# Macaron block: mixture-of-experts, multi-head attention, then a second mixture-of-experts

A Trainium2 kernel in raw Bass, and a series of changes to it. Each change is traced through the code, then its result is given.

The kernel loops over two sequences of 1024 tokens, and every engine runs its own instruction stream, ordered against the others only by counted semaphores. PE multiplies operands split into high and low parts into PSUM; ACT does copies, exponentials and high-part splits; DVE does low-part splits and PSUM evacuation; Pool adds terms and stores the output; SP issues the loads. Small PE results pass through a numbered queue of PSUM banks: `aux_full` counts units that PE has filled, `aux_drained` counts units that DVE has emptied, and `NUMBER` gives each attention unit its place. Attention runs as 64 steps with three places each, and the expert layers run as pairs of weight tiles through two `gu_raw` slots.

## The inputs

The reference program's inputs, by name, type and shape:

~~~text
L0_attn_x: float32 [2, 1024, 512]
L0_attn_w_qkv: float32 [1536, 512]
L0_attn_w_out: float32 [512, 512]
L0_attn_b_out: float32 [512]
L0_ffn_gate_up_proj: float32 [8, 704, 512]
L0_ffn_down_proj: float32 [8, 512, 352]
L0_ffn_router_w: float32 [8, 512]
~~~

## The kernel

This version passes the check below. Parts that the changes do not touch are left out, as marked.

~~~python
from contextlib import ExitStack, contextmanager
import concourse.bass as bass
from concourse import mybir
ALU = mybir.AluOpType
ACT = mybir.ActivationFunctionType
AX = mybir.AxisListType
F32 = mybir.dt.float32
F32R = mybir.dt.float32r
P = 128
BANK = 512
class Count:
    def __init__(self, seq, per_seq, credit=0):
        self.base, self.per_seq, self.n = seq * per_seq + credit, per_seq, 0
    def next(self, k=1):
        self.n += k
        return self.base + self.n
    def now(self):
        return self.base + self.n
    def ago(self, k):
        return self.base + (self.n - k)
@contextmanager
def looped(i, times, per_turn):
    before = [(c, c.base, c.n) for c in per_turn]
    for c, k in per_turn.items():
        c.base = c.base + i * k
    yield
    for c, base, n in before:
        assert c.n - n == per_turn[c], (c.n - n, per_turn[c])
        c.base, c.n = base, n + per_turn[c] * times
def macaron_block(nc, x, w_gu, w_dn, w_router, w_qk, w_v, w_out, b_out, expert_rows, key_blocks, out):
    D = x.shape[1]
    KC = D // P
    SEQS = 2
    TOK = x.shape[0] // SEQS
    TT = TOK // P
    HALVES = TOK // BANK
    TPH = TT // HALVES
    NE = w_router.shape[2]
    PAIRS = w_dn.shape[0]
    TILES = 2 * PAIRS
    HEADS, DH = 16, 32
    HG = P // DH
    GROUPS = HEADS // HG
    STACK = 3 * DH
    SCALE = float(DH) ** -0.5
    EPS = 1e-5
    LOOP_PAIRS = (PAIRS - 3) // 2
    assert TILES * P == expert_rows.shape[1] and PAIRS == 3 + 2 * LOOP_PAIRS and HALVES == 2
    A_UNITS = HG * (TT * HALVES + HALVES)
    MOE_AUX = TT + HALVES + 1 + HALVES + TILES * HALVES
    FINISH = GROUPS * HALVES * (1 + TT)
    ATT_AUX = GROUPS * (2 * HALVES + A_UNITS + HALVES) + FINISH
    AUX = 2 * MOE_AUX + TT + ATT_AUX
    GU = 2 * TILES * HALVES
    DN = 2 * PAIRS * TT + TT
    ST = GROUPS * HALVES * TT * 2
    STEPS = GROUPS * HALVES * TT
    STEP_LINKS = 3 * (7 + TT) + 2 * 9 + GROUPS * 2 * HALVES + HEADS * 2 + GROUPS * HALVES * 2 + 2
    assert AUX % 2 == 0 and DN % 2 == 0
    with ExitStack() as ctx:
        def sb(where, name, shape, dt=F32):
            return where.enter_context(nc.sbuf_tensor(name, shape, dt))
        def sem(name):
            return ctx.enter_context(nc.semaphore(name))
# ... lines 65 to 143 left out
        gu_ps = ctx.enter_context(nc.psum_tensor("gu_ps", [P, 4, BANK], F32))
        aux_ps = ctx.enter_context(nc.psum_tensor("aux_ps", [P, 2, BANK], F32))
        dn_ps = ctx.enter_context(nc.psum_tensor("dn_ps", [P, 2, BANK], F32))
# ... lines 147 to 175 left out
        below_ready, max_ready = sem("below_ready"), sem("max_ready")
        inv_ready = sem("inv_ready")
        sums_drained = sem("sums_drained")
        w_ready, outT_ready = sem("w_ready"), sem("outT_ready")
        aux_full, gate_full, up_full, dn_full = sem("aux_full"), sem("gate_full"), sem("up_full"), sem("dn_full")
        scores_full, out_full, v_full = sem("scores_full"), sem("out_full"), sem("v_full")
        probs_used = sem("probs_used")
        x_rows = x.rearrange("(s t p) d -> s p t d", s=SEQS, p=P)
        out_rows = out.rearrange("(s t p) d -> s p t d", s=SEQS, p=P)
        WO_STEP = (GROUPS - 1) * HALVES * TT + 1
        SPLIT_STEP = 5
        INVERT_STEP = [TT - 1, 2]
        V_AHEAD = 2
        PROJ = [(0, 0), (1, 0), (0, 1), (1, 1)]
        PROJ_STEP = {(0, 0): TT - 1, (1, 0): TT + TPH - 1, (0, 1): 2 * TT - 1, (1, 1): 2 * TT - 1}
        FIRST_STEP = 3
        def queue_bank(k):
            if MOE_AUX + TT <= k < MOE_AUX + TT + ATT_AUX:
                return gu_ps[:, 2 + k % 4, :] if k % 4 < 2 else aux_ps[:, k % 4 - 2, :]
            return aux_ps[:, k % 2, :]
        A_GAP = 4
        def a_units():
            units = []
            for h in range(HG):
                for k in range(TT * HALVES):
                    if h and k == A_GAP:
                        units += [("row", h - 1, n) for n in range(HALVES)]
                    units.append(("scores", h, k // HALVES, k % HALVES))
            return units + [("row", HG - 1, n) for n in range(HALVES)]
        def attention_steps():
            steps = [[[], [], []] for _ in range(STEPS + 1)]
            for g in range(GROUPS):
                at = g * HALVES * TT
                steps[at + 1][0] += [("beta", g, n) for n in range(HALVES)]
                if g + 1 < GROUPS:
                    units = a_units()
                    places = [(st, pl) for st in range(FIRST_STEP, HALVES * TT - 1) for pl in range(3)]
                    for k, (st, pl) in enumerate(places):
                        steps[at + st][pl] += units[len(units) * k // len(places):len(units) * (k + 1) // len(places)]
                if g + 2 < GROUPS:
                    for part, n in PROJ:
                        steps[at + PROJ_STEP[part, n]][2].append(("proj", g + 2, part, n))
            for half in range(GROUPS * HALVES - 1):
                for j in range(TT):
                    steps[(half + 1) * TT + 1 + j][0 if j else 1] += ([("sum", half)] if j == 0 else []) + [("block", half, j)]
            return steps
        def last_units():
            half = GROUPS * HALVES - 1
            return [("sum", half)] + [("block", half, j) for j in range(TT)]
        def first_units():
            units = [("v", t) for t in range(TPH)] + [("proj", 0, part, n) for part, n in PROJ]
            units += [("v", t) for t in range(TPH, TPH + V_AHEAD)]
            rest = [("v", t) for t in range(TPH + V_AHEAD, TT)] + [("proj", 1, part, n) for part, n in PROJ]
            maxima = [("A", 0, u) for u in a_units()]
            for k, u in enumerate(rest):
                units += maxima[len(maxima) * k // len(rest):len(maxima) * (k + 1) // len(rest)]
                units.append(u)
            return units
        def all_units():
            order = [u for u in first_units() if u[0] != "v"]
            for st, places in enumerate(attention_steps()):
                for u in sum(places, []):
                    order.append(("A", st // (HALVES * TT) + 1, u) if u[0] in ("scores", "row") else u)
            return order + last_units()
        NUMBER = {u: k for k, u in enumerate(all_units())}
        assert len(NUMBER) == ATT_AUX
        UNIT_DMAS = 16 * 3 * HG
        STACKED = GROUPS - 1
        HEAD_DMAS = 16 * 3 * 2
        def first_slot(part, lo, n):
            return (part * 2 + lo) * HALVES + n
        block = ctx.enter_context(nc.Block())
        @block.sync
        def _(sp):
            sp.dma_start(router_raw[:], w_router).then_inc(const_in, 16)
            sp.dma_start(key_rows[STACK:STACK + 2 * TT, :], key_blocks).then_inc(const_in, 16)
            def load_sel():
                sp.dma_start(sel_all[:].rearrange("e j r -> e (j r)"), expert_rows).then_inc(sel_in, 16)
            load_sel()
            with sp.Fori(0, SEQS) as seq:
# ... lines 256 to 268 left out
                for n in range(HALVES):
                    tiles = slice(n * TPH, (n + 1) * TPH)
                    sp.dma_start(x_first[:, tiles, :], x_rows[seq][:, tiles, :]).then_inc(x_in[n], 16)
                load_moe()
                sp.wait_ge(gu_hi_done, hi_c.now() + 2)
                sp.wait_ge(gu_lo_done, lo_c.now() + 2)
                sp.dma_start(gu_raw[:].rearrange("p a d -> p (a d)"), w_v).then_inc(attn_w_in, 16)
                before_units = drained_c.next(MOE_AUX + TT)
                for g in range(GROUPS):
                    if g == 0:
                        sp.wait_ge(aux_drained, before_units)
                        sp.dma_start(first_out[:, 0, :], b_out.partition_broadcast(P)).then_inc(bias_in, 16)
                    else:
                        sp.wait_ge(aux_drained, before_units + (NUMBER[("proj", g - 1) + PROJ[-1]] + 1))
                    sp.dma_start(qk_raw[:].rearrange("p a c f -> p (a c f)"), w_qk[g]).then_inc(qk_w_in, 16)
                    if g == 1:
# ... lines 285 to 291 left out
                    for k, (part, n) in enumerate(PROJ if g else []):
                        sp.wait_ge(aux_drained, before_units + (NUMBER[("proj", g, part, n)] + 1))
                        for r in range(3):
                            src = qkT_lo if r == 2 - part else qkT_hi
                            for h in range(HG):
                                sp.dma_start((kst if part else qst)[g % 2][r * DH:(r + 1) * DH, h, n * BANK:(n + 1) * BANK].bitcast(F32),
                                             src[h * DH:(h + 1) * DH, k % 2, :].bitcast(F32)).then_inc(stack_in[k], 16)
                sp.dma_start(wo_raw[:].rearrange("p c d -> p (c d)"), w_out).then_inc(attn_w_in, 16)
                sp.wait_ge(probs_used, seq * STEPS + (2 + STEPS))
# ... lines 301 to 305 left out
        def _(pool):
# ... lines 307 to 313 left out
            with pool.Fori(0, SEQS) as seq:
                drained_c = Count(seq, AUX, 2)
                drained_c.next(MOE_AUX + TT)
                pool.wait_ge(bias_in, seq * 16 + 16)
                pool.wait_ge(aux_drained, drained_c.now())
                for t in range(TT):
                    nc.gpsimd.tensor_tensor(x_sb[:, t, :], x_sb[:, t, :], first_out[:, 0, :], ALU.add).then_inc(bias_added, 1)
                first = drained_c.now()
                for half in range(GROUPS * HALVES):
                    last = half == GROUPS * HALVES - 1
                    for j in range(1, TT):
                        pool.wait_ge(aux_drained, first + (NUMBER[("block", half, j)] + 1))
                        if half or j > 1:
                            pool.wait_ge(terms_added, seq * (GROUPS * HALVES * (TT - 1)) + (half * (TT - 1) + j - 1))
# ... lines 328 to 335 left out
                for n in range(HALVES):
                    pool.wait_ge(dn_drained, seq * DN + (2 + DN - (HALVES - 1 - n) * TPH))
                    tiles = slice(n * TPH, (n + 1) * TPH)
                    pool.dma_start(out_rows[seq][:, tiles, :], x_sb[:, tiles, :]).then_inc(x_out[n], 16)
                for n in range(HALVES):
                    pool.wait_ge(x_out[n], (seq + 1) * 16)
                pool.sem_inc(x_free, 1)
        @block.scalar
        def _(act):
# ... lines 345 to 351 left out
            with act.Fori(0, SEQS) as seq:
# ... lines 353 to 363 left out
                def load_table(function):
                    nc.scalar.activation(table_out[:], ident[:, 0:1], function)
                def layer_norm(src, router=False):
                    load_table(ACT.Sqrt)
                    act.wait_ge(var_ready, var_c.next())
                    nc.scalar.activation(ln[:, 1, :], ln[:, 0, :], ACT.Sqrt).then_inc(std_ready, 1)
                    act.wait_ge(ln_ready, ln_c.next())
                    for t in range(TT):
                        if t >= 2:
                            act.wait_ge(aux_full, full_c.next(2 if router and t - 2 == TPH else 1))
                        nc.scalar.activation(h_sb[:, t % 2, :], src[:, t, :], ACT.Identity,
                                             scale=ln[:, 4, t:t + 1], bias=ln[:, 5, t:t + 1]).then_inc(h_ready, 1)
                    full_c.next(2)
                def split_gu(s, j):
                    act.wait_ge(gu_in[s], gin_c[s].next() * 16)
                    nc.scalar.activation(sel[:, s, :], sel_all[:, bass.ds(j, 1), :], ACT.Copy)
                    nc.scalar.activation(gu_hi[:, s, :], gu_raw[:, s, :], ACT.Copy).then_inc(gu_hi_done, 1)
                def split_dn(s0):
                    act.wait_ge(dn_in, din_c.next() * 16)
                    nc.scalar.activation(dn_hi[:, s0:s0 + 2, :], dn_raw[:], ACT.Copy).then_inc(dn_hi_done, 1)
                def pair(p, split_next, first=False, s0=None):
                    s0 = s0 if s0 is not None else 2 * (p % 2)
                    if not first:
                        act.wait_ge(dn_full, dn_c.now())
                    if not (first and s0 == 0):
                        split_dn(s0)
                    for s in range(2):
# ... lines 391 to 395 left out
                        if split_next:
                            act.wait_ge(up_full, up_c.now())
                            if first and s0 == 0:
                                act.wait_ge(acts_done, up_c.now() + 2)
                            split_gu(s, p * 2 + 2 + s)
                def moe(src, split_v):
                    act.wait_ge(sel_in, seq * 16 + (16 if split_v else 32))
                    split_gu(0, 0)
# ... lines 404 to 419 left out
                    pair(PAIRS - 1, False)
                    act.wait_ge(up_full, up_c.now())
                    if split_v:
                        act.wait_ge(attn_w_in, seq * 32 + 16)
                        nc.scalar.activation(gu_hi[:], gu_raw[:], ACT.Copy).then_inc(attn_w_hi, 1)
                    dn_c.next(2 * TT)
                moe(x_first, True)
                full_c.n = MOE_AUX
                layer_norm(x_sb)
                drained_c.next(MOE_AUX + TT)
                def ones_for_max(slot):
                    for h in range(HG):
                        nc.scalar.activation(kst[slot][STACK:STACK + 2 * TT, h, :].rearrange("r (j k) -> r j k", k=P),
                                             key_rows[STACK:STACK + 2 * TT, :].unsqueeze(2).to_broadcast([2 * TT, TT, P]),
                                             ACT.Copy).then_inc(ones_in_stack, 1)
                def split_qk(g):
                    act.wait_ge(qk_w_in, qin_c.next() * 16)
                    nc.scalar.activation(qk_hi[:], qk_raw[:], ACT.Copy).then_inc(qk_w_hi, 1)
                split_qk(0)
                act.wait_ge(aux_drained, drained_c.now())
                ones_for_max(0)
                nc.scalar.activation(beta[:].rearrange("p t h d -> p (t h d)"), hT_hi[:].rearrange("p c t -> p (c t)")[:, 0:TT * P],
                                     ACT.Copy, scale=0.0).then_inc(beta_zero, 1)
                act.wait_ge(beta_zero, seq + 1)
                def blocks_beta(h):
                    act.wait_ge(below_ready, below_c.next())
                    nc.scalar.activation(beta[:, :, h, 0:TT], below_max[:], ACT.Exp, scale=SCALE).then_inc(beta_ready, 1)
                def copy_block(step):
                    half, j = divmod(step, TT)
                    act.wait_ge(out_full, out_c.next())
                    if half:
                        act.wait_ge(aux_drained, drained_c.base + (drained_c.n + NUMBER[("block", half - 1, j)] + 1))
                    nc.scalar.activation(block_out[:, j, :], dn_ps[:, 0, :], ACT.Copy).then_inc(out_copied, 1)
                for u in first_units():
                    if u[0] == "v":
                        act.wait_ge(v_full, seq * TT + (u[1] + 1))
                        nc.scalar.activation(v_sb[:, u[1], :], gu_ps[:, u[1] % 2, :], ACT.Copy).then_inc(v_drained, 1)
                    if u == ("v", TT - 1):
                        ones_for_max(1)
                    if u == ("v", TPH):
                        split_qk(1)
                    if u[0] == "A" and u[2][0] == "row" and u[2][2] == 0:
                        blocks_beta(u[2][1])
                for step, places in enumerate(attention_steps()):
                    if step < STEPS:
                        for pr in range(2):
                            act.wait_ge(scores_full, scores_c.next())
                            if pr == 0:
                                act.wait_ge(probs_used, used_c.next())
                            nc.scalar.activation(probsT[:, step % 2, 2 * pr:2 * pr + 2, :],
                                                 gu_ps[:, 0:2, :], ACT.Exp, scale=SCALE).then_inc(probs_ready, 1)
                            if pr == 0 and step:
                                copy_block(step - 1)
                    else:
                        copy_block(step - 1)
                    for u in sum(places, []):
                        if u[0] == "row" and u[2] == 0:
                            blocks_beta(u[1])
                    g = step // (HALVES * TT)
                    if step == g * HALVES * TT + SPLIT_STEP and g + 2 < GROUPS:
                        split_qk(g + 2)
                    if step == WO_STEP:
                        act.wait_ge(attn_w_in, seq * 32 + 32)
                        for quarter in stack_in:
                            act.wait_ge(quarter, (seq + 1) * (STACKED * UNIT_DMAS))
                        nc.scalar.activation(wo_hi[:], wo_raw[:], ACT.Copy).then_inc(attn_w_hi, 1)
                dn_c.next(TT)
                full_c.n = AUX - MOE_AUX
# ... lines 488 to 490 left out
        def _(dve):
# ... lines 492 to 512 left out
            with dve.Fori(0, SEQS) as seq:
# ... lines 514 to 521 left out
                def link(ins):
                    ins.then_inc(dve_step, 1)
                    dve.wait_ge(dve_step, step_c.next())
                def aux_unit():
                    bank = queue_bank(full_c.n)
                    dve.wait_ge(aux_full, full_c.next())
                    drained_c.next()
                    return bank
                def layer_norm(before_std=None, router=False):
                    v.tensor_tensor(moments[:, 0, :], stats[:, :, 1], stats[:, :, 4], ALU.add)
                    v.tensor_tensor(moments[:, 1, :], stats[:, :, 1], stats[:, :, 4], ALU.subtract)
                    link(v.tensor_tensor(moments[:, 2, :], stats[:, :, 2], stats[:, :, 5], ALU.add))
                    v.tensor_scalar(moments[:, 3, :], moments[:, 2, :], 1.0 / D, EPS, ALU.mult, ALU.add)
                    link(v.scalar_tensor_tensor(out=moments[:, 4, :], in0=moments[:, 1, :], scalar=0.25,
                                                in1=moments[:, 1, :], op0=ALU.mult, op1=ALU.mult))
                    v.tensor_tensor(ln[:, 0, :], moments[:, 3, :], moments[:, 4, :], ALU.add).then_inc(var_ready, 1)
                    if before_std:
                        before_std()
                    dve.wait_ge(std_ready, std_c.next())
                    link(v.reciprocal(ln[:, 2, :], ln[:, 1, :]))
                    link(v.tensor_tensor(ln[:, 3, :], ln[:, 2, :], ln[:, 2, :], ALU.mult))
                    link(v.scalar_tensor_tensor(out=ln[:, 3, :], in0=ln[:, 3, :], scalar=-0.5, in1=ln[:, 0, :],
                                                op0=ALU.mult, op1=ALU.mult))
                    link(v.scalar_tensor_tensor(out=ln[:, 4, :], in0=ln[:, 3, :], scalar=1.5, in1=ln[:, 2, :],
                                                op0=ALU.add, op1=ALU.mult))
                    v.scalar_tensor_tensor(out=ln[:, 5, :], in0=moments[:, 0, :], scalar=-0.5, in1=ln[:, 4, :],
                                           op0=ALU.mult, op1=ALU.mult).then_inc(ln_ready, 1)
                    for t in range(TT):
                        cols = slice(t * P, (t + 1) * P)
                        ps = aux_unit().rearrange("p (c q) -> p c q", c=KC)
                        link(v.tensor_copy(hT_hi[:, :, cols], ps))
                        v.tensor_tensor(hT_lo[:, :, cols], ps, hT_hi[:, :, cols].bitcast(F32),
                                        ALU.subtract).then_inc(aux_drained, 1)
                        if router and (t + 1) % TPH == 0:
                            half = slice((t // TPH) * BANK, (t // TPH + 1) * BANK)
                            v.tensor_copy(logitsT_sb[:, half], aux_unit()[0:2 * NE, :]).then_inc(aux_drained, 1)
                def route():
                    ps = aux_unit()[:, 0:TT * 2 * NE].rearrange("p (t e) -> p t e", t=TT)
                    link(v.tensor_copy(logits_lo[:], ps[:, :, NE:2 * NE]))
                    v.tensor_tensor(logits[:], ps[:, :, 0:NE], logits_lo[:], ALU.add).then_inc(aux_drained, 1)
                    dve.wait_ge(aux_drained, drained_c.now())
                    link(v.tensor_reduce(top[:], logits[:], AX.X, ALU.max))
                    v.tensor_tensor(shifted[:], logits[:], top[:].to_broadcast([P, TT, NE]),
                                    ALU.subtract).then_inc(shifted_ready, 1)
                    for e in range(NE):
                        for cols, op in ((slice(0, e + 1), ALU.is_gt), (slice(e + 1, NE), ALU.is_ge)):
                            k = cols.stop - cols.start
                            if k:
                                ins = v.tensor_tensor(beats[:, e, :, cols], logits[:, :, e:e + 1].to_broadcast([P, TT, k]),
                                                      logits[:, :, cols], op)
                    link(ins)
                    link(v.tensor_reduce(rank[:], beats[:].rearrange("p a t e -> p t e a"), AX.X, ALU.add))
                    dve.wait_ge(exp_ready, exp_c.next())
                    link(v.scalar_tensor_tensor(out=picked[:], in0=rank[:], scalar=2.0, in1=expd[:],
                                                op0=ALU.is_lt, op1=ALU.mult))
                    link(v.tensor_reduce(total[:], picked[:], AX.X, ALU.add))
                    link(v.reciprocal(inv_total[:], total[:]))
                    link(v.tensor_tensor(combine[:], picked[:], inv_total[:].to_broadcast([P, TT, NE]), ALU.mult))
                    link(v.tensor_copy(combine_s[:, :, 0:NE], combine[:]))
                    v.tensor_tensor(combine_s[:, :, NE:2 * NE], combine[:], combine_s[:, :, 0:NE].bitcast(F32),
                                    ALU.subtract).then_inc(combine_ready, 1)
                    for n in range(HALVES):
                        ps = aux_unit()
                        v.tensor_copy(combineT[:, n * BANK:(n + 1) * BANK], ps[0:2 * NE, :]).then_inc(aux_drained, 1)
                def split_gu(s):
                    dve.wait_ge(gu_hi_done, ghi_c.next())
                    v.tensor_tensor(gu_lo[:, s, :], gu_raw[:, s, :], gu_hi[:, s, :].bitcast(F32),
                                    ALU.subtract).then_inc(gu_lo_done, 1)
                def evacuate(s0, split_next):
                    dve.wait_ge(dn_hi_done, dhi_c.next())
                    v.tensor_tensor(dn_lo[:, s0:s0 + 2, :], dn_raw[:], dn_hi[:, s0:s0 + 2, :].bitcast(F32),
                                    ALU.subtract).then_inc(dn_lo_done, 1)
                    for s in range(2):
                        for n in range(HALVES):
                            cols = slice(n * BANK, (n + 1) * BANK)
                            dve.wait_ge(silu_ready, silu_c.next())
                            ps = aux_unit()
                            v.tensor_tensor(scaled[:, n, :], silu[:, n, :], ps, ALU.mult).then_inc(aux_drained, 1)
                            dve.wait_ge(up_full, up_c.next())
                            dve.wait_ge(aux_drained, drained_c.now())
                            v.tensor_tensor(acts[:, n, :], scaled[:, n, :], gu_ps[:, 2 + n, :],
                                            ALU.mult).then_inc(acts_done, 1)
                            dve.wait_ge(acts_done, acts_c.next())
                            v.tensor_copy(act_hi[:, s0 + s, cols], acts[:, n, :]).then_inc(act_hi_done, 1)
                            dve.wait_ge(act_hi_done, act_hi_c.next())
                            v.tensor_tensor(act_lo[:, s0 + s, cols], acts[:, n, :],
                                            act_hi[:, s0 + s, cols].bitcast(F32), ALU.subtract).then_inc(act_ready, 1)
                        if split_next:
                            split_gu(s)
                def tile_stats(t):
                    dve.wait_ge(dn_drained, dn_c.now() + (1 if t < TT - 1 else 2))
                    ins = v.bn_stats(stats[:, t, :], x_sb[:, t, :])
                    if t == TT - 1:
                        link(ins)
                def add_down(src=x_sb, last=False):
                    for t in range(TT):
                        at = dn_c.n % 2
                        dve.wait_ge(dn_full, dn_c.next())
                        v.scalar_tensor_tensor(out=x_sb[:, t, :], in0=dn_ps[:, at, :], scalar=0.5, in1=src[:, t, :],
                                               op0=ALU.mult, op1=ALU.add).then_inc(dn_drained, 1)
                        if last and t:
                            tile_stats(t - 1)
                    if last:
                        tile_stats(TT - 1)
                def moe(first):
                    if first:
                        layer_norm(before_std=lambda: split_gu(0), router=True)
                        split_gu(1)
                    else:
                        layer_norm(router=True)
                    route()
                    evacuate(0, True)
                    evacuate(2, True)
                    if first:
                        dve.wait_ge(x_free, seq + 1)
                    add_down(x_first if first else x_sb)
                    per = {full_c: 4 * HALVES, drained_c: 4 * HALVES, silu_c: 4 * HALVES, up_c: 4 * HALVES,
                           acts_c: 4 * HALVES, act_hi_c: 4 * HALVES, ghi_c: 4, dhi_c: 2, dn_c: 2 * TT}
                    with dve.Fori(0, LOOP_PAIRS) as i:
                        with looped(i, LOOP_PAIRS, per):
                            evacuate(0, True)
                            add_down()
                            evacuate(2, True)
                            add_down()
                    evacuate(0, False)
                    add_down()
                    if first:
                        dve.wait_ge(attn_w_hi, seq * 2 + 1)
                        v.tensor_tensor(gu_lo[:], gu_raw[:], gu_hi[:].bitcast(F32), ALU.subtract).then_inc(attn_w_lo, 1)
                    add_down(last=first)
                for t in range(TT):
                    if t % TPH == 0:
                        dve.wait_ge(x_in[t // TPH], seq * 16 + 16)
                    stat = v.bn_stats(stats[:, t, :], x_first[:, t, :])
                link(stat)
                moe(True)
                layer_norm()
                def split_qk():
                    dve.wait_ge(qk_w_hi, qhi_c.next())
                    v.tensor_tensor(qk_lo[:], qk_raw[:], qk_hi[:].bitcast(F32), ALU.subtract).then_inc(qk_w_lo, 1)
                split_qk()
                def proj_unit(g, part, n):
# ... lines 664 to 672 left out
                    link(v.tensor_copy(hi, ps))
                    v.tensor_tensor(lo, ps, hi.bitcast(F32), ALU.subtract).then_inc(aux_drained, 1)
                def a_unit(g, u):
                    if u[0] == "scores":
                        _, h, qt, kh = u
                        ps = aux_unit().rearrange("p (j k) -> p j k", k=P)
                        v.tensor_reduce(block_max[:, qt, kh * TPH:(kh + 1) * TPH], ps, AX.X, ALU.max).then_inc(aux_drained, 1)
                        if (qt, kh) == (TT - 1, HALVES - 1):
                            dve.wait_ge(aux_drained, drained_c.now())
                            v.tensor_scalar(neg_max[:], block_max[:], -1.0, None, ALU.mult)
                            link(v.tensor_reduce(full_max[:], block_max[:], AX.X, ALU.max))
# ... lines 684 to 690 left out
                    else:
                        _, h, n = u
                        ps = aux_unit()
                        v.tensor_copy(qst[g % 2][STACK:STACK + 2 * TT, h, n * BANK:(n + 1) * BANK],
                                      ps[0:2 * TT, :]).then_inc(aux_drained, 1)
                def weights(half):
                    n = half % HALVES
# ... lines 698 to 705 left out
                def finish_unit(u):
                    if u[0] == "sum":
                        ps = aux_unit()
                        v.tensor_copy(inv_sum[:], ps).then_inc(aux_drained, 1)
                        return
                    _, half, j = u
                    ps = aux_unit()
                    if j >= 3:
                        dve.wait_ge(terms_added, seq * (GROUPS * HALVES * (TT - 1)) + (half * (TT - 1) + j - 2))
                    if j == 0 and half > HALVES:
                        dve.wait_ge(outT_ready, seq * (GROUPS * HALVES) + half)
                    dve.wait_ge(out_copied, seq * STEPS + (half * TT + j + 2))
                    out = term[:, j % 2, :] if j else acc[:]
                    v.tensor_tensor(out, block_out[:, j, :], ps, ALU.mult).then_inc(aux_drained, 1)
                def split_out(src, half):
                    g, n = divmod(half, HALVES)
                    cols = slice(n * BANK, (n + 1) * BANK)
                    link(v.tensor_copy(hT_hi[:, g, cols], src))
                    v.tensor_tensor(hT_lo[:, g, cols], src, hT_hi[:, g, cols].bitcast(F32),
                                    ALU.subtract).then_inc(outT_ready, 1)
# ... lines 726 to 745 left out
                for step, places in enumerate(attention_steps()):
# ... lines 747 to 755 left out
                    if 0 <= half < GROUPS * HALVES - 1 and step % TT == INVERT_STEP[half % HALVES]:
                        dve.wait_ge(aux_drained, before_units + (NUMBER[("sum", half)] + 1))
                        v.reciprocal(inv_sum[:], inv_sum[:]).then_inc(inv_ready, 1)
                    for place in range(3):
                        for u in places[place]:
# ... lines 761 to 764 left out
                            elif u[0] == "beta":
                                v.tensor_copy(betaT[:, u[2] * BANK:(u[2] + 1) * BANK], aux_unit()).then_inc(aux_drained, 1)
                            else:
                                finish_unit(u)
# ... lines 769 to 774 left out
                split_gu(1)
                dve.wait_ge(aux_drained, before_units + (NUMBER[("sum", GROUPS * HALVES - 1)] + 1))
                dve.wait_ge(bias_added, (seq + 1) * TT)
                for t in range(TT):
# ... lines 779 to 781 left out
                    dve.wait_ge(dn_full, dn_c.next())
                    v.tensor_tensor(x_sb[:, t, :], dn_ps[:, at, :], x_sb[:, t, :], ALU.add).then_inc(dn_drained, 1)
                    if t:
                        tile_stats(t - 1)
# ... lines 786 to 790 left out
        def _(pe):
            def product(ps, lhs, rhs, last=None):
                parts = [(c, a, b) for a, b in ((0, 0), (0, 1), (1, 0)) for c in range(KC)]
                for n, (c, a, b) in enumerate(parts):
                    mm = pe.matmul(ps, lhs(c, a), rhs(c, b), start=n == 0, stop=n == len(parts) - 1)
                return mm
# ... lines 797 to 799 left out
            with pe.Fori(0, SEQS) as seq:
# ... lines 801 to 811 left out
                def aux_bank():
                    k = aux_c.n
                    aux_c.next()
                    pe.wait_ge(aux_drained, aux_c.ago(2) if MOE_AUX + TT <= k < MOE_AUX + TT + ATT_AUX else aux_c.now())
                    return queue_bank(k)
                def drained(unit):
                    pe.wait_ge(aux_drained, aux_c.base + (unit + 1 + 2))
                def hT(lo, c, cols):
                    return (hT_lo if lo else hT_hi)[:, c, cols]
                def transposes(tiles):
                    for t in tiles:
                        pe.wait_ge(h_ready, h_c.next())
                        ps = aux_bank()
                        for c in range(KC):
                            mm = pe.transpose(ps[:, c * P:(c + 1) * P], h_sb[:, t % 2, c * P:(c + 1) * P], ident[:])
                        mm.then_inc(aux_full, 1)
                def weights(s, part):
                    return lambda c, lo: (gu_lo if lo else gu_hi)[:, s % 2, (part * KC + c) * P:(part * KC + c + 1) * P]
                def weights_split():
                    pe.wait_ge(gu_hi_done, ghi_c.next())
                    pe.wait_ge(gu_lo_done, glo_c.next())
                def gate(s, n):
                    pe.wait_ge(silu_ready, gate_c.next())
                    product(gu_ps[:, n, :], weights(s, 0),
                            lambda c, lo: hT(lo, c, slice(n * BANK, (n + 1) * BANK))).then_inc(gate_full, 1)
                def combine_weights(s, n):
                    ps = aux_bank()
                    pe.matmul(ps, sel[:, s % 2, :], combineT[:, n * BANK:(n + 1) * BANK],
                              start=True, stop=True).then_inc(aux_full, 1)
                def up(s, n):
                    pe.wait_ge(acts_done, up_c.next())
                    product(gu_ps[:, 2 + n, :], weights(s, 1),
                            lambda c, lo: hT(lo, c, slice(n * BANK, (n + 1) * BANK))).then_inc(up_full, 1)
                def gate_up():
                    for s in range(2):
                        weights_split()
                        for n in range(HALVES):
                            gate(s, n)
                            combine_weights(s, n)
                            up(s, n)
# ... lines 852 to 864 left out
                def logitsT(n):
                    cols = slice(n * BANK, (n + 1) * BANK)
                    ps = aux_bank()
                    for c in range(KC):
                        pe.matmul(ps[0:2 * NE, :], router[:, c, :], hT_hi[:, c, cols], start=c == 0, stop=False)
                    for c in range(KC):
                        mm = pe.matmul(ps[0:NE, :], router[:, c, 0:NE], hT_lo[:, c, cols], start=False, stop=c == KC - 1)
                    mm.then_inc(aux_full, 1)
                def logits():
                    drained(aux_c.n - 1)
                    ps = aux_bank()
                    for t in range(TT):
                        mm = pe.matmul(ps[:, t * 2 * NE:(t + 1) * 2 * NE], logitsT_sb[:, t * P:(t + 1) * P],
                                       ident[0:2 * NE, 0:2 * NE], start=True, stop=True)
                    mm.then_inc(aux_full, 1)
# ... lines 880 to 916 left out
                def combine_rows():
                    pe.wait_ge(combine_ready, cw_c.next())
                    for n in range(HALVES):
                        ps = aux_bank()
                        for q in range(TPH):
                            mm = pe.transpose(ps[0:2 * NE, q * P:(q + 1) * P],
                                              combine_s[:, n * TPH + q, :].bitcast(F32), ident[:])
                        mm.then_inc(aux_full, 1)
                    drained(aux_c.n - 1)
# ... lines 926 to 930 left out
                def w512(c, lo):
                    w = (gu_lo if lo else gu_hi)[:].rearrange("p a (b d) -> p (a b) d", d=D)
                    return w[:, c, :]
                pe.wait_ge(silu_ready, gate_c.now() + 2)
                def v_tile(t):
                    pe.wait_ge(v_drained, seq * TT + (t + 1))
                    product(gu_ps[:, t % 2, :], lambda c, lo: hT(lo, c, slice(t * P, (t + 1) * P)), w512).then_inc(v_full, 1)
                def proj_unit(g, part, n):
                    if (part, n) == PROJ[0]:
                        pe.wait_ge(qk_w_hi, qhi_c.next())
                        pe.wait_ge(qk_w_lo, qlo_c.next())
                    ps = aux_bank()
                    product(ps, lambda c, lo: (qk_lo if lo else qk_hi)[:, part, c, :],
                            lambda c, lo: hT(lo, c, slice(n * BANK, (n + 1) * BANK))).then_inc(aux_full, 1)
                def a_unit(g, u):
# ... lines 946 to 955 left out
                    else:
# ... lines 957 to 960 left out
                        for c in range(TPH):
                            mm = pe.transpose(ps[0:2 * TT, c * P:(c + 1) * P],
                                              neg_max_s[:, n * TPH + c, :, :].rearrange("p j b -> p (j b)").bitcast(F32), ident[:])
                    mm.then_inc(aux_full, 1)
                def beta_unit(g, n):
                    if n == 0:
                        pe.wait_ge(beta_ready, seq * HEADS + (g + 1) * HG)
                    ps = aux_bank()
                    for c in range(TPH):
                        mm = pe.transpose(ps[:, c * P:(c + 1) * P],
                                          beta[:, n * TPH + c, :, :].rearrange("p h d -> p (h d)"), ident[:])
                    mm.then_inc(aux_full, 1)
                def finish_unit(u):
                    if u[0] == "sum":
                        pe.wait_ge(w_ready, seq * (GROUPS * HALVES) + (u[1] + 1))
                        lhs = head_rows[:]
                    else:
                        lhs = block_rows[:, u[2], :]
                    ps = aux_bank()
                    pe.matmul(ps, lhs, w_hi[:], start=True, stop=False)
                    pe.matmul(ps, lhs, w_lo[:], start=False, stop=True).then_inc(aux_full, 1)
                def probs_v(step):
                    half, kt = divmod(step, TT)
                    g = half // HALVES
                    probs_c.next(2)
                    pe.wait_ge(probs_ready, probs_c.now())
                    pe.wait_ge(out_copied, seq * STEPS + (step + 1))
                    for h in range(HG):
                        mm = pe.matmul(dn_ps[h * DH:(h + 1) * DH, 0, :], v_sb[:, kt, g * P + h * DH:g * P + (h + 1) * DH],
                                       probsT[:, step % 2, h, :], start=True, stop=True, tile_position=(0, h * DH))
                    mm.then_inc(out_full, 1)
                def roinv_sums(step):
# ... lines 993 to 1041 left out
                for t in range(TT):
                    if t % TPH == 0:
                        pe.wait_ge(outT_ready, seq * (GROUPS * HALVES) + (GROUPS * HALVES - 1 + t // TPH))
                    at = dn_c.n % 2
                    pe.wait_ge(dn_drained, dn_c.next())
# ... lines 1047 to 1052 left out
def kernel(L0_attn_x, L0_attn_w_qkv, L0_attn_w_out, L0_attn_b_out, L0_ffn_gate_up_proj, L0_ffn_down_proj,
# ... lines 1054 to 1057 left out
    def own(a):
        return np.ascontiguousarray(a)
    shape = L0_attn_x.shape
    D = shape[-1]
    KC = D // P
    E, H2, _ = L0_ffn_gate_up_proj.shape
    H = H2 // 2
    TILES = E * H // P
# ... lines 1066 to 1076 left out
    expert_rows = np.tile(np.equal(np.arange(E)[:, None], rows[None, :]), (2, 1)).astype(np.float32)
# ... lines 1078 to 1083 left out
    args = [nc.dram_tensor(n, a.shape, F32, kind="ExternalInput").ap() for n, a in arrays.items()]
    out = nc.dram_tensor("out", arrays["x"].shape, F32, kind="ExternalOutput").ap()
# ... lines 1086 to 1089 left out
~~~

## The check

Each version is built for the chip and then run in the instruction-level simulator with its race detector on. The run must end, and the outputs must be finite and agree with the reference within bounds. A version can fail by a data race (a PSUM bank conflict among them), a semaphore race, a deadlock, NaN or inf, wrong values, a read of memory that it has not written, or a refusal by the build. The simulator fills memory that was never written with NaN and refuses most reads of bytes that still belong to an earlier tile.

## Change 1, to the kernel above

~~~diff
--- before.py
+++ after.py
@@ -217,11 +217,12 @@
                         steps[at + PROJ_STEP[part, n]][2].append(("proj", g + 2, part, n))
             for half in range(GROUPS * HALVES - 1):
                 for j in range(TT):
-                    steps[(half + 1) * TT + 1 + j][0 if j else 1] += ([("sum", half)] if j == 0 else []) + [("block", half, j)]
+                    steps[(half + 1) * TT + max(j, 1)][1].append(("block", half, j))
+                steps[(half + 1) * TT + 1][2].append(("sum", half))
             return steps
         def last_units():
             half = GROUPS * HALVES - 1
-            return [("sum", half)] + [("block", half, j) for j in range(TT)]
+            return [("block", half, 0), ("sum", half)] + [("block", half, j) for j in range(1, TT)]
         def first_units():
             units = [("v", t) for t in range(TPH)] + [("proj", 0, part, n) for part, n in PROJ]
             units += [("v", t) for t in range(TPH, TPH + V_AHEAD)]
@@ -435,12 +436,6 @@
                 def split_qk(g):
                     act.wait_ge(qk_w_in, qin_c.next() * 16)
                     nc.scalar.activation(qk_hi[:], qk_raw[:], ACT.Copy).then_inc(qk_w_hi, 1)
-                split_qk(0)
-                act.wait_ge(aux_drained, drained_c.now())
-                ones_for_max(0)
-                nc.scalar.activation(beta[:].rearrange("p t h d -> p (t h d)"), hT_hi[:].rearrange("p c t -> p (c t)")[:, 0:TT * P],
-                                     ACT.Copy, scale=0.0).then_inc(beta_zero, 1)
-                act.wait_ge(beta_zero, seq + 1)
                 def blocks_beta(h):
                     act.wait_ge(below_ready, below_c.next())
                     nc.scalar.activation(beta[:, :, h, 0:TT], below_max[:], ACT.Exp, scale=SCALE).then_inc(beta_ready, 1)
@@ -451,6 +446,14 @@
                         act.wait_ge(aux_drained, drained_c.base + (drained_c.n + NUMBER[("block", half - 1, j)] + 1))
                     nc.scalar.activation(block_out[:, j, :], dn_ps[:, 0, :], ACT.Copy).then_inc(out_copied, 1)
                 for u in first_units():
+                    if u == ("v", 1):
+                        split_qk(0)
+                    if u == ("v", 3):
+                        act.wait_ge(aux_drained, drained_c.now())
+                        ones_for_max(0)
+                        nc.scalar.activation(beta[:].rearrange("p t h d -> p (t h d)"), hT_hi[:].rearrange("p c t -> p (c t)")[:, 0:TT * P],
+                                             ACT.Copy, scale=0.0).then_inc(beta_zero, 1)
+                        act.wait_ge(beta_zero, seq + 1)
                     if u[0] == "v":
                         act.wait_ge(v_full, seq * TT + (u[1] + 1))
                         nc.scalar.activation(v_sb[:, u[1], :], gu_ps[:, u[1] % 2, :], ACT.Copy).then_inc(v_drained, 1)
@@ -468,7 +471,7 @@
                                 act.wait_ge(probs_used, used_c.next())
                             nc.scalar.activation(probsT[:, step % 2, 2 * pr:2 * pr + 2, :],
                                                  gu_ps[:, 0:2, :], ACT.Exp, scale=SCALE).then_inc(probs_ready, 1)
-                            if pr == 0 and step:
+                            if step and pr == (step % TT == 1):
                                 copy_block(step - 1)
                     else:
                         copy_block(step - 1)
@@ -606,15 +609,17 @@
                             dve.wait_ge(act_hi_done, act_hi_c.next())
                             v.tensor_tensor(act_lo[:, s0 + s, cols], acts[:, n, :],
                                             act_hi[:, s0 + s, cols].bitcast(F32), ALU.subtract).then_inc(act_ready, 1)
-                        if split_next:
+                        if s < split_next:
                             split_gu(s)
                 def tile_stats(t):
                     dve.wait_ge(dn_drained, dn_c.now() + (1 if t < TT - 1 else 2))
                     ins = v.bn_stats(stats[:, t, :], x_sb[:, t, :])
                     if t == TT - 1:
                         link(ins)
-                def add_down(src=x_sb, last=False):
+                def add_down(src=x_sb, split_next=False, last=False):
                     for t in range(TT):
+                        if split_next and t == TPH:
+                            split_gu(1)
                         at = dn_c.n % 2
                         dve.wait_ge(dn_full, dn_c.next())
                         v.scalar_tensor_tensor(out=x_sb[:, t, :], in0=dn_ps[:, at, :], scalar=0.5, in1=src[:, t, :],
@@ -630,20 +635,20 @@
                     else:
                         layer_norm(router=True)
                     route()
-                    evacuate(0, True)
-                    evacuate(2, True)
+                    evacuate(0, 2)
+                    evacuate(2, 1)
                     if first:
                         dve.wait_ge(x_free, seq + 1)
-                    add_down(x_first if first else x_sb)
+                    add_down(x_first if first else x_sb, split_next=True)
                     per = {full_c: 4 * HALVES, drained_c: 4 * HALVES, silu_c: 4 * HALVES, up_c: 4 * HALVES,
                            acts_c: 4 * HALVES, act_hi_c: 4 * HALVES, ghi_c: 4, dhi_c: 2, dn_c: 2 * TT}
                     with dve.Fori(0, LOOP_PAIRS) as i:
                         with looped(i, LOOP_PAIRS, per):
-                            evacuate(0, True)
-                            add_down()
-                            evacuate(2, True)
-                            add_down()
-                    evacuate(0, False)
+                            evacuate(0, 1)
+                            add_down(split_next=True)
+                            evacuate(2, 1)
+                            add_down(split_next=True)
+                    evacuate(0, 0)
                     add_down()
                     if first:
                         dve.wait_ge(attn_w_hi, seq * 2 + 1)
@@ -971,11 +976,9 @@
                                           beta[:, n * TPH + c, :, :].rearrange("p h d -> p (h d)"), ident[:])
                     mm.then_inc(aux_full, 1)
                 def finish_unit(u):
-                    if u[0] == "sum":
+                    if u[0] == "block" and u[2] == 0:
                         pe.wait_ge(w_ready, seq * (GROUPS * HALVES) + (u[1] + 1))
-                        lhs = head_rows[:]
-                    else:
-                        lhs = block_rows[:, u[2], :]
+                    lhs = head_rows[:] if u[0] == "sum" else block_rows[:, u[2], :]
                     ps = aux_bank()
                     pe.matmul(ps, lhs, w_hi[:], start=True, stop=False)
                     pe.matmul(ps, lhs, w_lo[:], start=False, stop=True).then_inc(aux_full, 1)
~~~

The change puts block 0 before the sum in every half, moves the w_ready wait to block 0, shifts a copy_block, defers some split_gu calls, and moves ACT's group-0 setup into the v loop. Two things are to be checked: whether copy_block's aux_drained wait can be met at its new place, and whether split_qk(0), ones_for_max(0) and the beta zeroing still precede their consumers.

With `TT` = 8, the `copy_block(step - 1)` of step 8h + 1 + j waits for block (h - 1, j). That block sits in place 1 of step 8h + max(j, 1): one step ahead of the copy for j from 1, and in the same step for j = 0. There the copy runs at pr 1, behind both exps. Its PE consumer `probs_v` takes `probs_c.next(2)` and needs both exps anyway, while block 0 goes out without a sum before it. The wait can be met. `w_ready` is taken at block 0, now the first unit of every half.

`split_qk(0)` runs at v tile 1. SP's load waits for `before_units`, which needs no v copy, and PE's group-0 projections follow tile 3 and wait for `qk_w_hi` and `qk_w_lo`. At tile 3 the `aux_drained` wait moved along with `ones_for_max(0)` and the beta write, so all eight `hT_hi` copies are covered. Group-0 maxima and `blocks_beta` come after tile 5, and ACT has waited for `beta_zero` by then.

Verdict: it passes the check.

Result: the version passed the check.

## Change 2, on top of change 1

~~~diff
--- before.py
+++ after.py
@@ -185,7 +185,7 @@
         WO_STEP = (GROUPS - 1) * HALVES * TT + 1
         SPLIT_STEP = 5
         INVERT_STEP = [TT - 1, 2]
-        V_AHEAD = 2
+        V_AHEAD = 3
         PROJ = [(0, 0), (1, 0), (0, 1), (1, 1)]
         PROJ_STEP = {(0, 0): TT - 1, (1, 0): TT + TPH - 1, (0, 1): 2 * TT - 1, (1, 1): 2 * TT - 1}
         FIRST_STEP = 3
~~~

The change raises V_AHEAD from 2 to 3, so first_units issues one more v tile before the group-0 maxima and spreads those maxima over one entry fewer. Two things are to be checked: whether v_tile rewrites a gu_ps bank only after v_drained covers its last copy, and whether ACT's waits in split_qk(1), ones_for_max(1) and blocks_beta can all be met in the new order.

`v_tile(t)` waits for `v_drained` at `seq * TT + (t + 1)`, and ACT raises it once per copy. The threshold depends on t alone, and `first_units` still lists tiles 0 to 7 in ascending order. Each rewrite of bank t % 2 therefore waits for the same copies wherever the maxima fall. The maxima go through `queue_bank`, to `gu_ps` banks 2 and 3 and `aux_ps`, never to `gu_ps` banks 0 and 1.

`split_qk(1)` follows the copy of tile 4. SP's load for g = 1 waits for group 0's projections, which stand before tile 4, so that wait is met. Tile 7 now follows 72 // 5 = 14 maxima instead of 24. All 14 are scores of head 0, short of its sixteenth, and DVE drains each with a `tensor_reduce` that waits for nothing of ACT. ACT thus reaches tile 7 and `ones_for_max(1)`.

The first row unit of each head stands at position 20, 38, 56 or 70 of the maxima, all behind tile 7. Head 0's sixteen scores precede its row unit, so the first `below_ready` needs no `blocks_beta` before it.

Verdict: it passes the check.

Result: the version passed the check.

## Change 3, on top of change 2

~~~diff
--- before.py
+++ after.py
@@ -635,11 +635,11 @@
                     else:
                         layer_norm(router=True)
                     route()
-                    evacuate(0, 2)
-                    evacuate(2, 1)
+                    evacuate(0, True)
+                    evacuate(2, True)
                     if first:
                         dve.wait_ge(x_free, seq + 1)
-                    add_down(x_first if first else x_sb, split_next=True)
+                    add_down(x_first if first else x_sb)
                     per = {full_c: 4 * HALVES, drained_c: 4 * HALVES, silu_c: 4 * HALVES, up_c: 4 * HALVES,
                            acts_c: 4 * HALVES, act_hi_c: 4 * HALVES, ghi_c: 4, dhi_c: 2, dn_c: 2 * TT}
                     with dve.Fori(0, LOOP_PAIRS) as i:
~~~

The change passes True to the two evacuate calls before the DVE loop in moe and drops split_next=True from the add_down after them. Two things are to be checked: whether gu_lo_done still reaches every value that weights_split waits for, slot 1 included, and whether ghi_c enters the loop in step with the gu_hi_done increments from ACT.

`evacuate` tests `if s < split_next:`, and `True` compares as 1. Each of the two calls therefore splits slot 0 and skips slot 1, and the following `add_down` leaves `split_next` at False. With the two splits in and after `layer_norm`, DVE raises `gu_lo_done` 2 + 1 + 1 = 4 times before the loop, where the version it starts from raises it 6 times. `weights_split` asks once per tile, so the layer is two splits short, and PE would stall at the fifth tile, because DVE's fifth split now stands behind that tile's own units.

The fourth split breaks sooner. ACT raises `gu_hi_done` in tile order, slots 0, 1, 0, 1 for tiles 0 to 3, and `ghi_c.next()` counts that one stream. DVE's splits now go to slots 0, 1, 0, 0. The fourth waits for count 4, which is tile 3 in slot 1, yet reads `gu_raw[:, 0, :]`.

For slot 0, ACT had by that count waited twice, up to 2 * 16 = 32 on `gu_in[0]`. The third load, tile 4, ends at 48, and nothing orders it before this read. DVE can read the slot while the DMA is writing it.

Verdict: it fails with a data race.

Result: the version failed with a data race.

~~~text
RaceCondition: Single-core race (core 0)
READ(gu_raw) without proper synchronization with prior op WRITE(gu_raw) that updates gu_in0 to 48, but this READ only waited on gu_in0 >= 32. The prior op is SDMA packets on HWDGE queue of SP (qSPDynamicHW) engines 0,1,2,3,4,5,6,7,8,9,10,11,12,13,14,15 (#11 on engine 0).
Prior Instruction I-89 :  SP DMACopy out=[dt.float32@gu_raw_set:[[2048, 128], [1, 1024]], R64[SP_bcreg0_lo:SP_bcreg0_hi]] in=[dt.float32@w_gu_set:R[SP_tmp_87][[1024, 128], [1, 1024]], R64[SP_bcreg0_lo:SP_bcreg0_hi]] queue=qSPDynamicHW mode=Copy oob_is_err=True cce_op=AluOpType.bypass single_packet=False ant_dge_precooked=True  update:S[gu_in0]+=16
[cut]
~~~
